# A change to a kernel

A Trainium2 kernel in Tile for eight cores. Each change is traced through the code before it is run; then its result is given, and at the end why.

## The inputs

From the reference program:

~~~python
kernel_name = 'mk_xattn_seq_d2_seqx_r2_433d2f'
~~~

The reference program's inputs, by name, type and shape, before any split over the cores:

~~~text
x: bfloat16 [4, 1024, 512]
ctx_1024: bfloat16 [4, 1024, 512]
L0_xattn_Wq1: bfloat16 [16, 512, 32]
L0_xattn_Wk1: bfloat16 [16, 512, 32]
L0_xattn_Wv1: bfloat16 [16, 512, 32]
L0_xattn_Wq2: bfloat16 [16, 512, 32]
L0_xattn_Wk2: bfloat16 [16, 512, 32]
L0_xattn_Wv2: bfloat16 [16, 512, 32]
L0_xattn_ln1_g: bfloat16 [512]
L0_xattn_ln1_b: bfloat16 [512]
L0_xattn_ln2_g: bfloat16 [512]
L0_xattn_ln2_b: bfloat16 [512]
L0_xattn_ln3_g: bfloat16 [512]
L0_xattn_ln3_b: bfloat16 [512]
L0_xattn_fc1_w: bfloat16 [512, 512]
L0_xattn_fc1_b: bfloat16 [512]
L0_xattn_fc2_w: bfloat16 [512, 512]
L0_xattn_fc2_b: bfloat16 [512]
~~~

## The kernel

This version passes the check below.

~~~python
import numpy as np
import ml_dtypes
import concourse.bass as bass
import concourse.tile as tile
from concourse import mybir
from concourse.masks import make_identity
BF = mybir.dt.bfloat16
F32 = mybir.dt.float32
ALU = mybir.AluOpType
ACTF = mybir.ActivationFunctionType
AX = mybir.AxisListType
H, D, DK, S, B = 16, 512, 32, 1024, 4
EPS = 1e-5
NPT = 18
PVLAG = 8
GROUPS = [list(range(8))]
SCALE = 1.0 / np.sqrt(32.0)
def input_shard_spec():
    four = (("core_a", "core_b"), None, None)
    return {"x": four, "ctx_1024": four}
def _consts():
    p = np.arange(128)
    a = p % 64
    i = np.arange(64)
    diag = np.zeros((2, 128, 64), np.float32)
    tidx = np.zeros((2, 128, 8), np.float32)
    for c in range(2):
        lim = np.where(p < 64, 0, c - 1)
        diag[c] = (a[:, None] <= i[None, :] + lim[:, None])
        off = np.where(p < 64, c, 1 - c)
        tidx[c] = 128 * np.arange(8)[None, :] + 2 * a[:, None] + off[:, None]
    tidx2 = np.zeros((128, 8), np.float32)
    for cp in range(2):
        for m in range(4):
            tidx2[:, cp * 4 + m] = 256 * m + 2 * p + cp
    return diag.astype(ml_dtypes.bfloat16), tidx, tidx2
def kernel(tc, ins, outs):
    nc = tc.nc
    x, ctx = ins["x"], ins["ctx_1024"]
    W = {k: ins["L0_xattn_" + k] for k in (
        "Wq1", "Wk1", "Wv1", "Wq2", "Wk2", "Wv2", "ln1_g", "ln1_b", "ln2_g", "ln2_b",
        "ln3_g", "ln3_b", "fc1_w", "fc1_b", "fc2_w", "fc2_b")}
    out = outs[0]
    pid = nc.partition_id()
    par = nc.snap(pid % 2)
    bat = nc.snap(pid // 2)
    diag_np, tidx_np, tidx2_np = _consts()
    diag_d = nc.inline_tensor(diag_np, name="diagc")
    tidx_d = nc.inline_tensor(tidx_np, name="tidxc")
    tidx2_d = nc.inline_tensor(tidx2_np, name="tidx2c")
    from contextlib import ExitStack
    PE, ACT, DVE, POOL = (mybir.EngineType.PE, mybir.EngineType.Activation,
                          mybir.EngineType.DVE, mybir.EngineType.Pool)
    with ExitStack() as es:
        cp = es.enter_context(tc.tile_pool(name="const", bufs=1))
        big = es.enter_context(tc.tile_pool(name="big", bufs=1))
        stg = es.enter_context(tc.tile_pool(name="stg", bufs=3))
        ptp = es.enter_context(tc.tile_pool(name="pt", bufs=NPT))
        wk = es.enter_context(tc.tile_pool(name="wk", bufs=2))
        sm = es.enter_context(tc.tile_pool(name="sm", bufs=3))
        psp = es.enter_context(tc.tile_pool(name="ps", bufs=1, space=bass.MemoryType.PSUM))
        es.enter_context(tc.manual_schedule(engines={PE, ACT, DVE, POOL}))
        def bank(b, shape, dtype=F32):
            two = int(np.prod(shape[1:])) * (2 if dtype == BF else 4) > 2048
            return psp.tile(shape, dtype, name="bk%d%s" % (b, "w" if two else ""), offset=2048 * b)
        x_sb = big.tile([128, 8, D], BF, name="x_sb", tag="A")
        xv = x[0].rearrange("(j p two) d -> two p j d", p=64, two=2)
        nc.sync.dma_start(out=x_sb[0:64, :, :], in_=xv[bass.ds(par, 1)].squeeze(0))
        nc.scalar.dma_start(out=x_sb[64:128, :, :], in_=xv[bass.ds(1 - par, 1)].squeeze(0))
        def load_w(name, eng, pool, parts=((0, 16),)):
            t = pool.tile([128, H, 4, DK], BF, name="wst" if pool is stg else "w_" + name)
            wv = W[name].rearrange("h (p j) k -> p h (j k)", p=128)
            for a, b in parts:
                eng.dma_start(out=t[:, a:b].rearrange("p h j k -> p h (j k)"), in_=wv[:, a:b])
            return t
        def relayout(dst, src, h0, h1):
            nc.vector.tensor_copy(dst[:, :, 32 * h0:32 * h1].rearrange("p j (h k) -> p h j k", k=32), src[:, h0:h1])
        wk1n = load_w("Wk1", nc.sync, stg, ((0, 4), (4, 16)))
        wq1n = load_w("Wq1", nc.scalar, stg, ((0, 4), (4, 16)))
        wv1 = load_w("Wv1", nc.sync, big)
        x0T = cp.tile([128, 4], BF, name="x0T")
        nc.scalar.dma_start(out=x0T[:], in_=x[0, 0].rearrange("(p j) -> p j", p=128))
        diag = cp.tile([128, 64], BF, name="diag")
        nc.scalar.dma_start(out=diag[:], in_=diag_d[bass.ds(par, 1)].squeeze(0))
        tidx = cp.tile([128, 8], F32, name="tidx")
        nc.scalar.dma_start(out=tidx[:], in_=tidx_d[bass.ds(par, 1)].squeeze(0))
        xo = big.tile([128, 4, D], BF, name="xo")
        xov = x[0].rearrange("(m p two) d -> two p m d", p=128, two=2)
        nc.sync.dma_start(out=xo[:], in_=xov[bass.ds(par, 1)].squeeze(0))
        ctx_sb = big.tile([128, 2, 4, D], BF, name="ctx_sb")
        cv = ctx[0].rearrange("(m p two) d -> two p m d", p=128, two=2)
        for c in range(2):
            nc.sync.dma_start(out=ctx_sb[:, c], in_=cv[c])
        wk2n = load_w("Wk2", nc.sync, stg)
        wv2 = load_w("Wv2", nc.sync, big)
        wq2n = load_w("Wq2", nc.sync, stg)
        fcn = []
        for nme in ("fc1_w", "fc2_w"):
            t = stg.tile([128, 4, D], BF, name="wst")
            nc.sync.dma_start(out=t[:], in_=W[nme].rearrange("(c p) i -> p c i", p=128))
            fcn.append(t)
        tidx2 = cp.tile([128, 8], F32, name="tidx2")
        nc.sync.dma_start(out=tidx2[:], in_=tidx2_d[:, :])
        b1 = cp.tile([128, 4], BF, name="b1")
        nc.sync.dma_start(out=b1[:], in_=W["fc1_b"].rearrange("(c p) -> p c", p=128))
        bc = {}
        for nme in ("ln1_g", "ln1_b", "ln2_g", "ln2_b", "fc2_b", "ln3_g", "ln3_b"):
            t = cp.tile([128, D], BF, name="bc_" + nme)
            nc.sync.dma_start(out=t[:], in_=W[nme][:].partition_broadcast(128))
            bc[nme] = t
        ident = cp.tile([128, 128], BF, name="ident")
        make_identity(nc, ident[:])
        ones = cp.tile([128, 128], BF, name="ones")
        nc.vector.memset(ones[:], 1.0)
        mhalf = cp.tile([128, 1], F32, name="mhalf")
        nc.vector.memset(mhalf[:], -0.5)
        b1f = cp.tile([128, 4], F32, name="b1f")
        def vcopy(o, i):
            nc.vector.tensor_copy(o, i)
        def acopy(o, i):
            nc.scalar.copy(o, i)
        K1T = big.tile([128, 4, S], BF, name="K1T", tag="B")
        Q1T = big.tile([128, 4, 512], BF, name="Q1T")
        V1 = big.tile([128, 8, H, 33], BF, name="V1", tag="C")
        xT = big.tile([128, 4, S], BF, name="xT", tag="E")
        wk1 = big.tile([128, 4, H * DK], BF, name="wk1")
        wq1 = big.tile([128, 4, H * DK], BF, name="wq1")
        wk2 = big.tile([128, 4, H * DK], BF, name="wk2")
        wq2 = big.tile([128, 4, H * DK], BF, name="wq2")
        ctxT = big.tile([128, 4, S], BF, name="ctxT")
        dnx = [0]
        def dn(shape, dtype=F32):
            dnx[0] ^= 1
            return bank(6 + dnx[0], shape, dtype)
        def own_cols(k):
            return xT[:, k, :].rearrange("p (j two i) -> p j two i", two=2, i=64)[:, :, 0, :]
        def projT(dst, w, chunk, rhs_of_k, cpy, b=None):
            ps = dn([128, 512]) if b is None else bank(b, [128, 512])
            for k in range(4):
                nc.tensor.matmul(ps[:], w[:, k, 128 * chunk:128 * chunk + 128], rhs_of_k(k),
                                 start=(k == 0), stop=(k == 3))
            cpy(dst, ps[:])
        def k1_half(chunk, half, cpy=vcopy, b=None):
            projT(K1T[:, chunk, half * 512:(half + 1) * 512], wk1, chunk,
                  lambda k: xT[:, k, half * 512:(half + 1) * 512], cpy, b)
        def q1_all(chunk, cpy=vcopy, b=None):
            projT(Q1T[:, chunk, :], wq1, chunk, own_cols, cpy, b)
        def vproj(dst, w, src, t, cpy=vcopy, b=None):
            ps = dn([128, 512]) if b is None else bank(b, [128, 512])
            for k in range(4):
                nc.tensor.matmul(ps[:], src[:, k, t * 128:(t + 1) * 128], w[:, :, k, :], start=(k == 0), stop=(k == 3))
            cpy(dst[:, t, :, 0:32], ps[:].rearrange("p (h k) -> p h k", h=H))
        def block_q0(q0, name):
            bd = cp.tile([128, 4, 4], BF, name="bd_" + name)
            nc.vector.memset(bd[:], 0.0)
            for j in range(4):
                vcopy(bd[32 * j:32 * j + 32, :, j], q0[32 * j:32 * j + 32, :])
            return bd
        def row0_energy(ps, KT, bd, chs):
            for t in range(8):
                for i, ch in enumerate(chs):
                    nc.tensor.matmul(ps[:, t, 4 * i:4 * i + 4], KT[:, ch, t * 128:(t + 1) * 128],
                                     bd[:, ch, :], start=True, stop=True)
        def row0_count(ps, n, m1):
            nz = sm.tile([128, 8, H], F32, name="nz")[:, :, 0:n]
            nc.vector.tensor_scalar(nz, ps[:], 0.0, None, op0=ALU.not_equal)
            if m1 is not None:
                nc.vector.tensor_tensor(nz, nz, m1.unsqueeze(2).broadcast_to([128, 8, n]), op=ALU.mult)
            cnt = sm.tile([128, H], F32, name="cnt")[:, 0:n]
            nc.vector.tensor_reduce(cnt, nz.rearrange("p t h -> p h t"), axis=AX.X, op=ALU.add)
            cntb = sm.tile([128, H], BF, name="cntb")[:, 0:n]
            vcopy(cntb, cnt)
            return cntb
        def allsum(cntb, n, b=None):
            pl = dn([128, n]) if b is None else bank(b, [128, n])
            nc.tensor.matmul(pl[:], ones[:], cntb, start=True, stop=True)
            return pl
        def len_mask(pl, n, tix):
            ln = sm.tile([128, H], F32, name="ln")[:, 0:n]
            vcopy(ln, pl[:])
            vm = sm.tile([128, 8, H], F32, name="vm")[:, :, 0:n]
            nc.vector.tensor_tensor(vm, tix[:].unsqueeze(2).broadcast_to([128, 8, n]),
                                    ln.unsqueeze(1).broadcast_to([128, 8, n]), op=ALU.is_lt)
            return vm
        def mask_v(V, vm, h0, n):
            nc.gpsimd.tensor_tensor(V[:, :, h0:h0 + n, :], V[:, :, h0:h0 + n, :],
                                    vm.unsqueeze(3).broadcast_to([128, 8, n, 33]), op=ALU.mult)
        nc.gpsimd.memset(V1[:, :, :, 32], 1.0)
        for k in range(4):
            ps = bank((6, 7, 4, 5)[k], [128, S], BF)
            for j in range(8):
                nc.tensor.transpose(ps[:, j * 128:(j + 1) * 128], x_sb[:, j, k::4], ident[:])
            (acopy if k % 2 else vcopy)(xT[:, k, :], ps[:])
        relayout(wk1, wk1n, 0, 4)
        relayout(wq1, wq1n, 0, 4)
        k1_half(0, 0, acopy, 6)
        k1_half(0, 1, acopy, 4)
        q1_all(0, vcopy, 7)
        q0ps = bank(5, [128, 4])
        q0 = cp.tile([128, 4], BF, name="q0")
        bd1 = [None]
        relayout(wk1, wk1n, 4, 16)
        relayout(wq1, wq1n, 4, 16)
        m0 = cp.tile([128, 4], F32, name="m0")
        def do_q0():
            for ch in range(4):
                for k in range(4):
                    nc.tensor.matmul(q0ps[:, ch:ch + 1], wq1[:, k, 128 * ch:128 * ch + 128], x0T[:, k:k + 1],
                                     start=(k == 0), stop=(k == 3))
            vcopy(q0[:], q0ps[:])
            bd1[0] = block_q0(q0, "q1")
        def mask1_chain(ch):
            ps = dn([128, 8, 4])
            row0_energy(ps, K1T, bd1[0], [ch])
            cb = row0_count(ps, 4, None)
            yield
            pl = allsum(cb, 4)
            vm = len_mask(pl, 4, tidx)
            mask_v(V1, vm, 4 * ch, 4)
            yield
        def kq_gen(ch):
            for half in range(2):
                k1_half(ch, half)
                yield
            q1_all(ch)
            yield
            yield from mask1_chain(ch)
        def ctx_gen():
            for k in range(4):
                ps = dn([128, S], BF)
                for j in range(8):
                    nc.tensor.transpose(ps[:, j * 128:(j + 1) * 128], ctx_sb[:, j // 4, j % 4, k::4], ident[:])
                vcopy(ctxT[:, k, :], ps[:])
                if k == 1:
                    relayout(wk2, wk2n, 0, 16)
                yield
        K2T_box = []
        def k2_gen():
            K2T = big.tile([128, 4, S], BF, name="K2T", tag="A")
            K2T_box.append(K2T)
            for ch in range(4):
                for half in range(2):
                    projT(K2T[:, ch, half * 512:(half + 1) * 512], wk2, ch,
                          lambda k: ctxT[:, k, half * 512:(half + 1) * 512], vcopy)
                    yield
        fT = [big.tile([128, 4, D], BF, name="fT%d" % n) for n in range(2)]
        def fc_gen():
            relayout(wq2, wq2n, 0, 16)
            vcopy(b1f[:], b1[:])
            for n in range(2):
                for i in range(4):
                    ps = dn([128, 512], BF)
                    for o in range(4):
                        nc.tensor.transpose(ps[:, o * 128:(o + 1) * 128], fcn[n][:, o, i * 128:(i + 1) * 128], ident[:])
                    vcopy(fT[n][:, i, :], ps[:])
                    if i % 2:
                        yield
        def v1_gen():
            for t in range(8):
                vproj(V1, wv1, xT, t)
                if t == 3:
                    do_q0()
                yield
            yield from mask1_chain(0)
            nc.vector.tensor_reduce(m0[:], xo[:], axis=AX.X, op=ALU.max, apply_absolute_value=True)
            nc.vector.tensor_scalar(m0[:], m0[:], 0.0, None, op0=ALU.is_gt)
        def chain(*gs):
            for g in gs:
                yield from g
        def step(g, n=1):
            for _ in range(n):
                if next(g, "end") == "end":
                    return False
            return True
        z1 = big.tile([128, 4, D], F32, name="z1")
        Dall = big.tile([128, 2, 4, H], F32, name="Dall")
        pend = []
        pvt = {}
        def burst1(ch, j):
            w = 512 - 64 * j
            tiles = [bank(2 * p, [128, 2, 512]) for p in range(2)]
            for r in range(4):
                nc.tensor.matmul(tiles[r // 2][:, r % 2, 0:w], K1T[32 * r:32 * r + 32, ch, j * 128:(j + 1) * 128],
                                 Q1T[32 * r:32 * r + 32, ch, 64 * j:512], start=True, stop=True)
            pts = []
            for p in range(2):
                pt = ptp.tile([128, 2, 512], BF, name="pt")
                nc.scalar.activation(pt[:, :, 64 * j:512], tiles[p][:, :, 0:w], ACTF.Exp, scale=SCALE)
                nc.gpsimd.tensor_tensor(pt[:, :, 64 * j:64 * j + 64], pt[:, :, 64 * j:64 * j + 64],
                                        diag[:].unsqueeze(1).broadcast_to([128, 2, 64]), op=ALU.mult)
                if j % 2:
                    nc.gpsimd.memset(pt[:, :, 64 * j - 64:64 * j], 0.0)
                pts.append(pt)
            pend.append((ch, j, pts))
        def pv1(ch, j, pts):
            for p in range(2):
                if j == 0:
                    pvt[p] = bank(4 + p, [128, 4, 2, 33])
                pv = pvt[p]
                for m in range(j // 2, 4):
                    for h in range(2):
                        nc.tensor.matmul(pv[:, m, h, :], pts[p][:, h, m * 128:(m + 1) * 128],
                                         V1[:, j, 4 * ch + 2 * p + h, :],
                                         start=(j == 0 and m == 0 and h == 0), stop=(j == 7 and h == 1),
                                         skip_group_check=True)
            if j == 7:
                for p in range(2):
                    h0 = 4 * ch + 2 * p
                    pv = pvt[p]
                    vcopy(Dall[:, 0, :, h0:h0 + 2], pv[:, :, :, 32])
                    ri = sm.tile([128, 4, 2], F32, name="ri")
                    nc.vector.reciprocal(ri[:], Dall[:, 0, :, h0:h0 + 2])
                    nc.vector.tensor_tensor(ri[:], ri[:], m0[:].unsqueeze(2).broadcast_to([128, 4, 2]), op=ALU.mult)
                    nc.vector.tensor_tensor(
                        z1[:, :, 32 * h0:32 * h0 + 64].rearrange("p m (h k) -> p m h k", h=2),
                        pv[:, :, :, 0:32], ri[:].unsqueeze(3).broadcast_to([128, 4, 2, 32]), op=ALU.mult)
                c0 = 128 * ch
                eng = nc.vector if ch == 3 else nc.gpsimd
                eng.tensor_tensor(z1[:, :, c0:c0 + 128], z1[:, :, c0:c0 + 128], xo[:, :, c0:c0 + 128], op=ALU.add)
        bg = chain(v1_gen(), kq_gen(1), kq_gen(2), ctx_gen(), kq_gen(3), k2_gen(), fc_gen())
        counts = [3, 3, 3, 3, 2, 2, 2, 2] + [1] * 24
        need = 10 + 5 + 5 + 4 + 5 + 8 + 4 + 1
        done = sum(counts)
        LAG1 = 5
        for sl in range(32):
            burst1(sl // 8, sl % 8)
            n = counts[sl] + (1 if sl >= 8 and (sl - 8) < need - done else 0)
            step(bg, n)
            if len(pend) > LAG1:
                pv1(*pend.pop(0))
        while step(bg):
            pass
        while pend:
            pv1(*pend.pop(0))
        K2T = K2T_box[0]
        def ln_stats(y):
            st = sm.tile([128, 6], F32, name="st")
            nc.vector.bn_stats(st[:], y)
            mv = sm.tile([128, 2], F32, name="mv")
            nc.vector.bn_aggr(mv[:], st[:])
            nc.vector.tensor_scalar(mv[:, 1:2], mv[:, 1:2], EPS, None, op0=ALU.add)
            rs = sm.tile([128, 1], F32, name="rs")
            nc.gpsimd.tensor_tensor(rs[:], mv[:, 1:2], mhalf[:], op=ALU.pow)
            return mv, rs
        def ln_apply(o, y, mv, rs, g, b):
            nc.vector.scalar_tensor_tensor(y, y, mv[:, 0:1], bc[g][:], op0=ALU.subtract, op1=ALU.mult)
            nc.vector.scalar_tensor_tensor(o, y, rs[:], bc[b][:], op0=ALU.mult, op1=ALU.add)
        def transpose4(src_bf, strided, b):
            ps = bank(b, [128, 512], BF)
            for k in range(4):
                s = src_bf[:, k::4] if strided else src_bf[:, k * 128:(k + 1) * 128]
                nc.tensor.transpose(ps[:, k * 128:(k + 1) * 128], s, ident[:])
            return ps
        x1b = big.tile([128, 4, D], BF, name="x1b")
        mine = cp.tile([128, 8], BF, name="mine")
        m1o = cp.tile([128, 4], F32, name="m1o")
        Q2T = big.tile([128, 4, 512], BF, name="Q2T")
        V2 = big.tile([128, 8, H, 33], BF, name="V2", tag="E")
        nc.gpsimd.memset(V2[:, :, :, 32], 1.0)
        absj = wk.tile([128, D], BF, name="absj")
        def ln1(m):
            mv, rs = ln_stats(z1[:, m, :])
            ln_apply(x1b[:, m, :], z1[:, m, :], mv, rs, "ln1_g", "ln1_b")
            nc.scalar.activation(absj[:], x1b[:, m, :], ACTF.Abs, accum_out=m1o[:, m:m + 1])
        def q2_trans(m):
            ps = transpose4(x1b[:, m, :], True, 7)
            xt = wk.tile([128, 4, 128], BF, name="xt")
            acopy(xt[:], ps[:].rearrange("p (k t) -> p k t", k=4))
            return xt
        def q2_proj(m, xt):
            ps = bank(7, [128, 512])
            for ch in range(4):
                for k in range(4):
                    nc.tensor.matmul(ps[:, ch * 128:(ch + 1) * 128], wq2[:, k, 128 * ch:128 * ch + 128], xt[:, k, :],
                                     start=(k == 0), stop=(k == 3))
            acopy(Q2T[:, :, m * 128:(m + 1) * 128], ps[:].rearrange("p (c t) -> p c t", c=4))
        ln1(0)
        vproj(V2, wv2, ctxT, 0, acopy, 6)
        vproj(V2, wv2, ctxT, 1, acopy, 7)
        vproj(V2, wv2, ctxT, 2, acopy, 6)
        xt_ = q2_trans(0)
        ln1(1)
        vproj(V2, wv2, ctxT, 3, acopy, 6)
        q2_proj(0, xt_)
        extra = cp.tile([128, H], F32, name="extra")
        every = cp.tile([128, 8, 8], BF, name="every")
        def bubble_gen():
            ln1(2)
            xt = q2_trans(1)
            yield
            vproj(V2, wv2, ctxT, 4, vcopy, 6)
            q2_proj(1, xt)
            ln1(3)
            yield
            xt = q2_trans(2)
            vproj(V2, wv2, ctxT, 5, vcopy, 6)
            yield
            q2_proj(2, xt)
            nc.vector.tensor_scalar(m1o[:], m1o[:], 0.0, None, op0=ALU.is_gt)
            vcopy(mine[:, 0:4], m1o[:])
            vcopy(mine[:, 4:8], Q2T[:, :, 0])
            with tc.collective(replica_groups=GROUPS, shared_outs=[every[:]], sems=1) as cc:
                (recv,) = cc.sems
                inc = cc.remote_dma_broadcast_einops(every[:], mine[:], remote_sem=recv, repeat="R p f -> S p R f")
                cc.wait_inc(recv, inc, acquire=[every[:]])
            yield
            xt = q2_trans(3)
            vproj(V2, wv2, ctxT, 6, vcopy, 6)
            yield
            q2_proj(3, xt)
            vproj(V2, wv2, ctxT, 7, vcopy, 6)
            yield
            sel = cp.tile([128, 2, 8], BF, name="sel")
            vcopy(sel[:], every[:].rearrange("p (b c) f -> p b c f", c=2)[:, bass.ds(bat, 1)].squeeze(1))
            m1k = cp.tile([128, 8], F32, name="m1k")
            vcopy(m1k[:].rearrange("p (c m) -> p c m", c=2), sel[:, :, 0:4])
            bd2 = block_q0(sel[:, 0, 4:8], "q2")
            yield
            ps = bank(7, [128, 8, H])
            row0_energy(ps, K2T, bd2, range(4))
            cb = row0_count(ps, H, m1k[:])
            pl = allsum(cb, H, 6)
            vm2 = len_mask(pl, H, tidx2)
            kv = sm.tile([128, 8, H], F32, name="kv")
            nc.vector.tensor_tensor(kv[:], vm2, m1k[:].unsqueeze(2).broadcast_to([128, 8, H]), op=ALU.mult)
            for ch in range(4):
                mask_v(V2, kv[:, :, 4 * ch:4 * ch + 4], 4 * ch, 4)
            ex = sm.tile([128, 8, H], F32, name="ex")
            nc.vector.tensor_tensor(ex[:], vm2, kv[:], op=ALU.subtract)
            exc = sm.tile([128, H], F32, name="exc")
            nc.vector.tensor_reduce(exc[:], ex[:].rearrange("p t h -> p h t"), axis=AX.X, op=ALU.add)
            excb = sm.tile([128, H], BF, name="excb")
            vcopy(excb[:], exc[:])
            pse = allsum(excb[:], H, 7)
            vcopy(extra[:], pse[:])
            yield
        scr = [0]
        def next_sc(shape):
            t = bank(2 * (scr[0] % 3), shape)
            scr[0] += 1
            return t
        z2s = {}
        pv2t = [None]
        def burst2(m, ch, half, mid):
            tiles = [next_sc([128, 2, 4, 128]) for _ in range(2)]
            for tt in range(4):
                t = half * 4 + tt
                for r in range(4):
                    nc.tensor.matmul(tiles[r // 2][:, r % 2, tt, :], K2T[32 * r:32 * r + 32, ch, t * 128:(t + 1) * 128],
                                     Q2T[32 * r:32 * r + 32, ch, m * 128:(m + 1) * 128], start=True, stop=True)
            pts = []
            for p in range(2):
                pt = ptp.tile([128, 2, 4, 128], BF, name="pt")
                nc.scalar.activation(pt[:], tiles[p][:], ACTF.Exp, scale=SCALE)
                pts.append(pt)
                if p == 0:
                    for f in mid:
                        f()
            pend.append((m, ch, half, pts))
        def pv2(m, ch, half, pts):
            if ch % 2 == 0 and half == 0:
                pv2t[0] = bank(6, [128, 8, 33])
            pv = pv2t[0]
            for r in range(4):
                for tt in range(4):
                    t = half * 4 + tt
                    hh = 4 * (ch % 2) + r
                    nc.tensor.matmul(pv[:, hh, :], pts[r // 2][:, r % 2, tt, :], V2[:, t, 4 * ch + r, :],
                                     start=(hh == 0 and t == 0), stop=(t == 7), skip_group_check=True)
            if ch % 2 == 1 and half == 1:
                oc = ch // 2
                if oc == 0:
                    z2s[m] = wk.tile([128, D], F32, name="z2")
                z2 = z2s[m]
                po = wk.tile([128, 8, 33], F32, name="po")
                vcopy(po[:], pv[:])
                dsl = Dall[:, 1, m, 8 * oc:8 * oc + 8]
                nc.vector.tensor_tensor(dsl, po[:, :, 32], extra[:, 8 * oc:8 * oc + 8], op=ALU.add)
                ri = sm.tile([128, 8], F32, name="ri2")
                nc.vector.reciprocal(ri[:], dsl)
                nc.vector.tensor_scalar(ri[:], ri[:], m1o[:, m:m + 1], None, op0=ALU.mult)
                zz = z2[:, 256 * oc:256 * oc + 256]
                nc.vector.tensor_tensor(zz.rearrange("p (h k) -> p h k", h=8),
                                        po[:, :, 0:32], ri[:].unsqueeze(2).broadcast_to([128, 8, 32]), op=ALU.mult)
                nc.gpsimd.tensor_tensor(zz, zz, x1b[:, m, 256 * oc:256 * oc + 256], op=ALU.add)
                if oc == 1:
                    chains.append(post(m))
        chains = []
        mids = []
        gas = [big.tile([128, 8, D], BF, name="ga%d" % i, tag="BC"[i % 2]) for i in range(4)]
        def post(m):
            z2 = z2s[m]
            mv, rs = ln_stats(z2[:])
            x2 = wk.tile([128, D], BF, name="x2")
            ln_apply(x2[:], z2[:], mv, rs, "ln2_g", "ln2_b")
            yield
            x2b = wk.tile([128, D], BF, name="x2b")
            nc.gpsimd.tensor_scalar(x2b[:], bc["fc2_b"][:], m0[:, m:m + 1], None, op0=ALU.mult)
            nc.gpsimd.tensor_tensor(x2b[:], x2b[:], x2[:], op=ALU.add)
            yield
            ps = transpose4(x2, False, 7)
            xt = wk.tile([128, 4, 128], BF, name="xt")
            vcopy(xt[:], ps[:].rearrange("p (k t) -> p k t", k=4))
            yield
            ps = bank(7, [128, 512])
            for o in range(4):
                for i in range(4):
                    nc.tensor.matmul(ps[:, o * 128:(o + 1) * 128], fT[0][:, i, o * 128:(o + 1) * 128], xt[:, i, :],
                                     start=(i == 0), stop=(i == 3))
            hT = wk.tile([128, 4, 128], BF, name="hT")
            nc.vector.tensor_tensor(hT[:], ps[:].rearrange("p (o t) -> p o t", o=4),
                                    b1f[:].unsqueeze(2).broadcast_to([128, 4, 128]), op=ALU.add)
            nc.vector.tensor_scalar(hT[:], hT[:], 0.0, None, op0=ALU.max)
            yield
            ps2 = bank(7, [128, 512])
            for o in range(4):
                nc.tensor.matmul(ps2[:], hT[:, o, :], fT[1][:, o, :], start=(o == 0), stop=(o == 3))
            y3 = wk.tile([128, D], F32, name="y3")
            nc.vector.scalar_tensor_tensor(y3[:], ps2[:], m0[:, m:m + 1], x2b[:], op0=ALU.mult, op1=ALU.add)
            mv, rs = ln_stats(y3[:])
            x3 = wk.tile([128, D], BF, name="x3")
            ln_apply(x3[:], y3[:], mv, rs, "ln3_g", "ln3_b")
            yield
            yield
            ps = transpose4(x3, True, 7)
            xt3 = wk.tile([128, 4, 128], BF, name="xt3")
            vcopy(xt3[:], ps[:].rearrange("p (k t) -> p k t", k=4))
            yield
            s1 = next_sc([128, S])
            nm2 = sm.tile([128, 2], F32, name="nm2")
            for half in range(2):
                for k in range(4):
                    nc.tensor.matmul(s1[:, half * 512:(half + 1) * 512], xt3[:, k, :],
                                     ctxT[:, k, half * 512:(half + 1) * 512], start=(k == 0), stop=(k == 3))
            nm = sm.tile([128, 1], F32, name="nm")
            nc.vector.tensor_reduce(nm[:], s1[:], axis=AX.X, op=ALU.max, negate=True)
            pr = wk.tile([128, S], BF, name="pr")
            rsum = sm.tile([128, 1], F32, name="rsum")
            mids.append(lambda: nc.scalar.activation(pr[:], s1[:], ACTF.Exp, bias=nm[:], accum_out=rsum[:]))
            yield
            yield
            pst = bank(7, [128, S], BF)
            for t in range(8):
                nc.tensor.transpose(pst[:, t * 128:(t + 1) * 128], pr[:, t * 128:(t + 1) * 128], ident[:])
            pT = wk.tile([128, S], BF, name="pT")
            vcopy(pT[:], pst[:])
            yield
            ps3 = bank(7, [128, 512])
            for t in range(8):
                nc.tensor.matmul(ps3[:], pT[:, t * 128:(t + 1) * 128], ctx_sb[:, t // 4, t % 4, :],
                                 start=(t == 0), stop=(t == 7))
            rr = sm.tile([128, 1], F32, name="rr")
            nc.vector.reciprocal(rr[:], rsum[:])
            ob = wk.tile([128, D], BF, name="ob")
            nc.vector.scalar_tensor_tensor(ob[:], ps3[:], rr[:], x3[:], op0=ALU.mult, op1=ALU.add)
            ga = gas[m]
            with tc.collective(replica_groups=GROUPS, shared_outs=[ga[:]], sems=1) as cc:
                (recv,) = cc.sems
                inc = cc.remote_dma_broadcast_einops(ga[:], ob[:], remote_sem=recv, repeat="R p f -> S p R f")
                cc.wait_inc(recv, inc, acquire=[ga[:]])
            nc.sync.dma_start(out=out.rearrange("b (m p c) d -> m p b c d", p=128, c=2)[m],
                              in_=ga[:].rearrange("p (b c) d -> p b c d", c=2))
            yield
        bg = bubble_gen()
        for sl in range(32):
            mid, mids = mids, []
            burst2(sl // 8, (sl % 8) // 2, sl % 2, mid)
            if sl < 9:
                step(bg)
            lag = PVLAG if sl < 10 else max(1, PVLAG - (sl - 9))
            while len(pend) > lag:
                pv2(*pend.pop(0))
            chains = [c for c in chains if step(c)]
        while pend:
            pv2(*pend.pop(0))
        while chains:
            for f in mids:
                f()
            mids = []
            chains = [c for c in chains if step(c)]
~~~

## The check

Each version is built for the chip and then run in the instruction-level simulator with its race detector on. The run must end, and the outputs must be finite and agree with the reference within bounds. A version can fail by a data race, a semaphore race, a deadlock, NaN or inf, wrong values, a read of memory that it has not written, or a refusal by the build. The simulator fills memory that was never written with NaN and refuses most reads of bytes that still belong to an earlier tile. Tile gives a tile its slot at its first write; tiles of one tag take their slots in the order in which the code first writes them, while other ready work may be reordered; a deadlock over slots is found when the kernel is built. The race detector takes semaphore waits and drains, with what follows from them, as order. Queue order serves between TensorE's matmuls and transposes, except in the row-tile case below; on another engine it does not order a compute instruction's write after an earlier compute instruction's read, whatever the distance. It also counts as data races, when nothing orders them, two engines on one PSUM bank and 32-partition quadrant, reads included; two matmuls from different row tiles of one tiling mode into one bank and quadrant; and two Pool instructions in which different Q7 cores both read or both write the same 16 partitions, the cores being counted from each operand's start partition. A wait on an engine's compute instruction covers its earlier compute instructions. Most reads of SBUF or PSUM bytes last written under another tensor's name are refused, padding included.

## Change 1, to the kernel above

~~~diff
--- before.py
+++ after.py
@@ -15,6 +15,7 @@
 PVLAG = 8
 GROUPS = [list(range(8))]
 SCALE = 1.0 / np.sqrt(32.0)
+SAFE_LO, SAFE_HI = 1e-25, 1e30
 def input_shard_spec():
     four = (("core_a", "core_b"), None, None)
     return {"x": four, "ctx_1024": four}
@@ -33,7 +34,13 @@
     for cp in range(2):
         for m in range(4):
             tidx2[:, cp * 4 + m] = 256 * m + 2 * p + cp
-    return diag.astype(ml_dtypes.bfloat16), tidx, tidx2
+    tkey = np.zeros((3, S), np.float32)
+    tq = np.zeros((2, 128, 4), np.float32)
+    for c in range(2):
+        tkey[c] = tidx[c].T.reshape(-1)
+        tq[c] = 256 * np.arange(4)[None, :] + 2 * p[:, None] + c
+    tkey[2] = tidx2.T.reshape(-1)
+    return diag.astype(ml_dtypes.bfloat16), tidx, tidx2, tkey, tq
 def kernel(tc, ins, outs):
     nc = tc.nc
     x, ctx = ins["x"], ins["ctx_1024"]
@@ -44,10 +51,12 @@
     pid = nc.partition_id()
     par = nc.snap(pid % 2)
     bat = nc.snap(pid // 2)
-    diag_np, tidx_np, tidx2_np = _consts()
+    diag_np, tidx_np, tidx2_np, tkey_np, tq_np = _consts()
     diag_d = nc.inline_tensor(diag_np, name="diagc")
     tidx_d = nc.inline_tensor(tidx_np, name="tidxc")
     tidx2_d = nc.inline_tensor(tidx2_np, name="tidx2c")
+    tkey_d = nc.inline_tensor(tkey_np, name="tkeyc")
+    tq_d = nc.inline_tensor(tq_np, name="tqc")
     from contextlib import ExitStack
     PE, ACT, DVE, POOL = (mybir.EngineType.PE, mybir.EngineType.Activation,
                           mybir.EngineType.DVE, mybir.EngineType.Pool)
@@ -119,12 +128,13 @@
             nc.vector.tensor_copy(o, i)
         def acopy(o, i):
             nc.scalar.copy(o, i)
-        K1T = big.tile([128, 4, S], BF, name="K1T", tag="B")
+        K1T = big.tile([128, 4, S], BF, name="K1T")
         Q1T = big.tile([128, 4, 512], BF, name="Q1T")
-        V1 = big.tile([128, 8, H, 33], BF, name="V1", tag="C")
+        V1 = big.tile([128, 8, H, 33], BF, name="V1")
         xT = big.tile([128, 4, S], BF, name="xT", tag="E")
-        wk1 = big.tile([128, 4, H * DK], BF, name="wk1")
-        wq1 = big.tile([128, 4, H * DK], BF, name="wq1")
+        wkq1 = big.tile([128, 2, 4, H * DK], BF, name="wkq1", tag="B")
+        wk1, wq1 = wkq1[:, 0], wkq1[:, 1]
+        lens = cp.tile([128, 2, H], F32, name="lens")
         wk2 = big.tile([128, 4, H * DK], BF, name="wk2")
         wq2 = big.tile([128, 4, H * DK], BF, name="wq2")
         ctxT = big.tile([128, 4, S], BF, name="ctxT")
@@ -175,8 +185,7 @@
             pl = dn([128, n]) if b is None else bank(b, [128, n])
             nc.tensor.matmul(pl[:], ones[:], cntb, start=True, stop=True)
             return pl
-        def len_mask(pl, n, tix):
-            ln = sm.tile([128, H], F32, name="ln")[:, 0:n]
+        def len_mask(pl, n, tix, ln):
             vcopy(ln, pl[:])
             vm = sm.tile([128, 8, H], F32, name="vm")[:, :, 0:n]
             nc.vector.tensor_tensor(vm, tix[:].unsqueeze(2).broadcast_to([128, 8, n]),
@@ -215,7 +224,7 @@
             cb = row0_count(ps, 4, None)
             yield
             pl = allsum(cb, 4)
-            vm = len_mask(pl, 4, tidx)
+            vm = len_mask(pl, 4, tidx, lens[:, 0, 4 * ch:4 * ch + 4])
             mask_v(V1, vm, 4 * ch, 4)
             yield
         def kq_gen(ch):
@@ -272,7 +281,7 @@
                 if next(g, "end") == "end":
                     return False
             return True
-        z1 = big.tile([128, 4, D], F32, name="z1")
+        z1 = big.tile([128, 4, D], F32, name="z1", tag="C")
         Dall = big.tile([128, 2, 4, H], F32, name="Dall")
         pend = []
         pvt = {}
@@ -358,7 +367,7 @@
         V2 = big.tile([128, 8, H, 33], BF, name="V2", tag="E")
         nc.gpsimd.memset(V2[:, :, :, 32], 1.0)
         absj = wk.tile([128, D], BF, name="absj")
-        def ln1(m):
+        def ln1(m, z1=z1):
             mv, rs = ln_stats(z1[:, m, :])
             ln_apply(x1b[:, m, :], z1[:, m, :], mv, rs, "ln1_g", "ln1_b")
             nc.scalar.activation(absj[:], x1b[:, m, :], ACTF.Abs, accum_out=m1o[:, m:m + 1])
@@ -384,18 +393,8 @@
         q2_proj(0, xt_)
         extra = cp.tile([128, H], F32, name="extra")
         every = cp.tile([128, 8, 8], BF, name="every")
-        def bubble_gen():
-            ln1(2)
-            xt = q2_trans(1)
-            yield
-            vproj(V2, wv2, ctxT, 4, vcopy, 6)
-            q2_proj(1, xt)
-            ln1(3)
-            yield
-            xt = q2_trans(2)
-            vproj(V2, wv2, ctxT, 5, vcopy, 6)
-            yield
-            q2_proj(2, xt)
+        m1k = cp.tile([128, 8], F32, name="m1k")
+        def share_row0():
             nc.vector.tensor_scalar(m1o[:], m1o[:], 0.0, None, op0=ALU.is_gt)
             vcopy(mine[:, 0:4], m1o[:])
             vcopy(mine[:, 4:8], Q2T[:, :, 0])
@@ -403,16 +402,9 @@
                 (recv,) = cc.sems
                 inc = cc.remote_dma_broadcast_einops(every[:], mine[:], remote_sem=recv, repeat="R p f -> S p R f")
                 cc.wait_inc(recv, inc, acquire=[every[:]])
-            yield
-            xt = q2_trans(3)
-            vproj(V2, wv2, ctxT, 6, vcopy, 6)
-            yield
-            q2_proj(3, xt)
-            vproj(V2, wv2, ctxT, 7, vcopy, 6)
-            yield
+        def cross_mask_gen():
             sel = cp.tile([128, 2, 8], BF, name="sel")
             vcopy(sel[:], every[:].rearrange("p (b c) f -> p b c f", c=2)[:, bass.ds(bat, 1)].squeeze(1))
-            m1k = cp.tile([128, 8], F32, name="m1k")
             vcopy(m1k[:].rearrange("p (c m) -> p c m", c=2), sel[:, :, 0:4])
             bd2 = block_q0(sel[:, 0, 4:8], "q2")
             yield
@@ -420,7 +412,7 @@
             row0_energy(ps, K2T, bd2, range(4))
             cb = row0_count(ps, H, m1k[:])
             pl = allsum(cb, H, 6)
-            vm2 = len_mask(pl, H, tidx2)
+            vm2 = len_mask(pl, H, tidx2, lens[:, 1, :])
             kv = sm.tile([128, 8, H], F32, name="kv")
             nc.vector.tensor_tensor(kv[:], vm2, m1k[:].unsqueeze(2).broadcast_to([128, 8, H]), op=ALU.mult)
             for ch in range(4):
@@ -434,6 +426,30 @@
             pse = allsum(excb[:], H, 7)
             vcopy(extra[:], pse[:])
             yield
+        def cross_mask():
+            for _ in cross_mask_gen():
+                pass
+        def bubble_gen():
+            ln1(2)
+            xt = q2_trans(1)
+            yield
+            vproj(V2, wv2, ctxT, 4, vcopy, 6)
+            q2_proj(1, xt)
+            ln1(3)
+            yield
+            xt = q2_trans(2)
+            vproj(V2, wv2, ctxT, 5, vcopy, 6)
+            yield
+            q2_proj(2, xt)
+            share_row0()
+            yield
+            xt = q2_trans(3)
+            vproj(V2, wv2, ctxT, 6, vcopy, 6)
+            yield
+            q2_proj(3, xt)
+            vproj(V2, wv2, ctxT, 7, vcopy, 6)
+            yield
+            yield from cross_mask_gen()
         scr = [0]
         def next_sc(shape):
             t = bank(2 * (scr[0] % 3), shape)
@@ -485,6 +501,8 @@
                 nc.gpsimd.tensor_tensor(zz, zz, x1b[:, m, 256 * oc:256 * oc + 256], op=ALU.add)
                 if oc == 1:
                     chains.append(post(m))
+                    if m == 3:
+                        chains.append(flag_gen())
         chains = []
         mids = []
         gas = [big.tile([128, 8, D], BF, name="ga%d" % i, tag="BC"[i % 2]) for i in range(4)]
@@ -560,6 +578,30 @@
                 cc.wait_inc(recv, inc, acquire=[ga[:]])
             nc.sync.dma_start(out=out.rearrange("b (m p c) d -> m p b c d", p=128, c=2)[m],
                               in_=ga[:].rearrange("p (b c) d -> p b c d", c=2))
+            yield
+        flagi = cp.tile([128, 1], mybir.dt.int32, name="flagi")
+        def flag_gen():
+            lo = sm.tile([128, 128], F32, name="lo")
+            dfl = Dall[:].rearrange("p a m h -> p (a m h)")
+            nc.vector.tensor_scalar(lo[:], dfl, SAFE_LO, None, op0=ALU.is_ge)
+            nc.vector.scalar_tensor_tensor(lo[:], dfl, SAFE_HI, lo[:], op0=ALU.is_le, op1=ALU.mult)
+            okm = sm.tile([128, 1], F32, name="okm")
+            nc.vector.tensor_reduce(okm[:], lo[:], axis=AX.X, op=ALU.min)
+            bad = cp.tile([128, 2], BF, name="bad")
+            nc.vector.tensor_scalar(bad[:], okm[:].broadcast_to([128, 2]), 0.5, None, op0=ALU.is_lt)
+            yield
+            bads = cp.tile([128, 8, 2], BF, name="bads")
+            with tc.collective(replica_groups=GROUPS, shared_outs=[bads[:]], sems=1) as cc:
+                (recv,) = cc.sems
+                inc = cc.remote_dma_broadcast_einops(bads[:], bad[:], remote_sem=recv, repeat="R p f -> S p R f")
+                cc.wait_inc(recv, inc, acquire=[bads[:]])
+            yield
+            yield
+            fps = bank(6, [128, 16])
+            nc.tensor.matmul(fps[:], ones[:], bads[:].rearrange("p r f -> p (r f)"), start=True, stop=True)
+            fm = sm.tile([128, 1], F32, name="fm")
+            nc.vector.tensor_reduce(fm[:], fps[:], axis=AX.X, op=ALU.max)
+            vcopy(flagi[:], fm[:])
             yield
         bg = bubble_gen()
         for sl in range(32):
@@ -578,3 +620,77 @@
                 f()
             mids = []
             chains = [c for c in chains if step(c)]
+        def attn_max(e, pen, m, h, KT, QT, V, tkey, lim, mrow, z, mk):
+            ch, r = h // 4, h % 4
+            ps = bank(0, [128, S])
+            for half in range(2):
+                nc.tensor.matmul(ps[:, half * 512:(half + 1) * 512],
+                                 QT[32 * r:32 * r + 32, ch, m * 128:(m + 1) * 128],
+                                 KT[32 * r:32 * r + 32, ch, half * 512:(half + 1) * 512], start=True, stop=True)
+            nc.vector.tensor_scalar(pen[:], tkey[:], lim, -3e38, op0=ALU.is_gt, op1=ALU.mult)
+            if mrow is None:
+                nc.vector.tensor_tensor(e[:], ps[:], pen[:], op=ALU.add)
+            else:
+                nc.vector.tensor_tensor(e[:], ps[:], mrow[:], op=ALU.mult)
+                nc.vector.tensor_tensor(e[:], e[:], pen[:], op=ALU.add)
+            nm = sm.tile([128, 1], F32, name="nm")
+            nc.vector.tensor_reduce(nm[:], e[:], axis=AX.X, op=ALU.max, negate=True)
+            nc.vector.tensor_scalar(nm[:], nm[:], float(SCALE), None, op0=ALU.mult)
+            P = ptp.tile([128, S], BF, name="pt")
+            den = sm.tile([128, 1], F32, name="rsum")
+            nc.scalar.activation(P[:], e[:], ACTF.Exp, bias=nm[:], scale=SCALE, accum_out=den[:])
+            pst = bank(7, [128, S], BF)
+            for t in range(8):
+                nc.tensor.transpose(pst[:, t * 128:(t + 1) * 128], P[:, t * 128:(t + 1) * 128], ident[:])
+            PT = ptp.tile([128, S], BF, name="pt")
+            vcopy(PT[:], pst[:])
+            po = bank(6, [128, 33])
+            for t in range(8):
+                nc.tensor.matmul(po[:], PT[:, t * 128:(t + 1) * 128], V[:, t, h, :], start=(t == 0), stop=(t == 7))
+            nc.vector.reciprocal(den[:], den[:])
+            nc.vector.tensor_scalar(z[:, 32 * h:32 * h + 32], po[:, 0:32], den[:], mk[:, m:m + 1],
+                                    op0=ALU.mult, op1=ALU.mult)
+        flag = nc.values_load(flagi[0:1, 0:1], min_val=0, max_val=128)
+        with tc.If(flag > 0):
+            lenm = sm.tile([128, 2, H], F32, name="lenm")
+            tq = sm.tile([128, 4], F32, name="tq")
+            nc.sync.dma_start(out=tq[:], in_=tq_d[bass.ds(par, 1)].squeeze(0))
+            tkey = stg.tile([128, S], F32, name="wst")
+            pen = stg.tile([128, S], F32, name="wst")
+            mrow = stg.tile([128, S], F32, name="wst")
+            e = big.tile([128, S], F32, name="e_max", tag="B")
+            nc.sync.dma_start(out=tkey[:], in_=tkey_d[bass.ds(par, 1), :].squeeze(0).partition_broadcast(128))
+            nc.vector.tensor_scalar(lenm[:, 0, :], lens[:, 0, :], -1.0, None, op0=ALU.add)
+            z1 = big.tile([128, 4, D], F32, name="z1", tag="C")
+            for m in range(4):
+                for h in range(H):
+                    lim = sm.tile([128, 1], F32, name="nm1")
+                    nc.vector.tensor_tensor(lim[:], tq[:, m:m + 1], lenm[:, 0, h:h + 1], op=ALU.min)
+                    attn_max(e, pen, m, h, K1T, Q1T, V1, tkey, lim[:], None, z1[:, m, :], m0)
+                nc.vector.tensor_tensor(z1[:, m, :], z1[:, m, :], xo[:, m, :], op=ALU.add)
+            for m in range(4):
+                ln1(m, z1)
+                q2_proj(m, q2_trans(m))
+            share_row0()
+            cross_mask()
+            ps = bank(0, [128, S])
+            for t in range(8):
+                dg = wk.tile([128, 128], BF, name="dg")
+                nc.vector.tensor_scalar(dg[:], ident[:], m1k[:, t:t + 1], None, op0=ALU.mult)
+                nc.tensor.matmul(ps[:, t * 128:(t + 1) * 128], ones[:], dg[:], start=True, stop=True)
+            vcopy(mrow[:], ps[:])
+            for t in range(8):
+                vproj(V2, wv2, ctxT, t, vcopy, 4)
+            nc.vector.tensor_tensor(V2[:, :, :, 0:32], V2[:, :, :, 0:32],
+                                    m1k[:].unsqueeze(2).unsqueeze(3).broadcast_to([128, 8, H, 32]), op=ALU.mult)
+            nc.sync.dma_start(out=tkey[:], in_=tkey_d[2, :].partition_broadcast(128))
+            nc.vector.tensor_scalar(lenm[:, 1, :], lens[:, 1, :], -1.0, None, op0=ALU.add)
+            for m in range(4):
+                z2s[m] = wk.tile([128, D], F32, name="z2")
+                for h in range(H):
+                    attn_max(e, pen, m, h, K2T, Q2T, V2, tkey, lenm[:, 1, h:h + 1], mrow, z2s[m], m1o)
+                nc.vector.tensor_tensor(z2s[m][:], z2s[m][:], x1b[:, m, :], op=ALU.add)
+                g = post(m)
+                while step(g):
+                    while mids:
+                        mids.pop(0)()
~~~

### Trace

1. The diff, hunk by hunk.
 - Constants: `SAFE_LO, SAFE_HI`; `tkey` [3,1024] and `tq` [2,128,4] are added as inline DRAM tensors.
 - `K1T` leaves tag B and `V1` leaves tag C. `wk1, wq1` become the halves of `wkq1` [128,2,4,512], tag B. `lens` is new in `cp`.
 - `len_mask` takes its `ln` destination. `mask1_chain` passes a slice of `lens`.
 - `z1` takes tag C. `ln1` gets a default `z1` argument.
 - `bubble_gen` is split into `share_row0`, `cross_mask_gen` and the rest. `m1k` moves outward.
 - `flag_gen` is new: `lo`, `okm`, `bad`, `bads`, a collective, bank 6 and `flagi`. It is appended after `post(3)`.
 - `attn_max` is new: banks 0/1, 7 and 6, with tags `pt`, `nm`, `rsum`.
 - `tc.If(flag > 0)` is new: tags `lenm`, `tq`, `wst`, B (`e_max`), C (second `z1`), `nm1`, `dg`. It calls `share_row0`, `cross_mask` and `post(m)` again.

2. Space, in bytes per partition.
 - `big`: A 8192, wv1 4096, xo 4096, ctx_sb 8192, wv2 4096, K1T 8192, Q1T 4096, V1 8448, E 8448, B 8192, wk2 4096, wq2 4096, ctxT 8192, fT 8192, C 8192, Dall 512, x1b 4096, Q2T 4096. Sum 107520.
 - `stg` is 3·4096 = 12288, and `pt` is 18·2048 = 36864.
 - `wk` is 2·17696 = 35392, with `dg` at 256. `sm` is 3·3296 = 9888. `cp` is 8672.
 - Total 210624. The Trainium skill gives about 208 KiB usable, so about 2,200 bytes remain. Moving K1T and V1 out is paid for by moving `wkq1` and `z1` in.

3. Does the new `wkq1` layout serve its readers? `wkq1[:, 0]` is [128,4,512]. `relayout` writes `dst[:, :, 32*h0:32*h1]`, first 0:128 and then 128:512, and `projT` reads `w[:, k, 128*chunk:...]`. Both halves are written before chunks 1 to 3 are read. Shapes match.

4. `lens`: can a column be read unwritten? `lens[:, 0, 4*ch:4*ch+4]` is written for ch 0 to 3 by the four `mask1_chain` calls, and `lens[:, 1, :]` by `cross_mask_gen`. The fallback reads come later, under the same name. Every column has a writer.

5. `flag_gen` reads all of `Dall`, 2·4·16 = 128 values.
 - Half 0 is written by `pv1` at j == 7 for each ch and p. Half 1 is written for m = 0..3 and oc = 0,1, the last in the same `pv2` call that appends `flag_gen`.
 - `fps` in bank 6 comes after the final `pv2`, since that call is the last entry of `pend`.
 - Every rank receives all eight `bads` and sums them over partitions, so `flagi` is equal on all cores and lies in 0..128, agreeing with `max_val=128`. All cores take the same branch, so the fallback's collectives are not entered by a subset.

6. `attn_max` operands.
 - The K=32 matmuls take QT and KT from the same 32r partitions.
 - `ps` [128,1024] fp32 is two banks, and each matmul output is one bank.
 - VectorE takes one PSUM input per instruction (`ps` with `pen`, `ps` with `mrow`). Both pointer scalars in the last `tensor_scalar` are fp32.
 - `pst` is 2048 bytes, one bank. These operands are legal by the printed lines.

7. Tag B with bufs=1, in order of first write:
 - `wkq1`: the first relayouts.
 - `gas[0]`: the collective in `post(0)` of the main path.
 - `gas[2]`: the collective in `post(2)` of the main path.
 - `e_max`: `attn_max` in the fallback.

 `wkq1` is last read by `q1_all(3)`, long before `gas[0]` is written, so that handover is clean. Before the change, `gas[0]` was last read by the output DMA of `post(0)`, so `gas[2]` could follow.

8. Does anything touch `gas[0]` after `gas[2]` takes the slot?
 - The fallback ends with `g = post(m)` for m = 0..3. The body of `post` says `ga = gas[m]`, broadcasts into `ga[:]`, then reads `ga[:]` in `nc.sync.dma_start(out=out...)`.
 - `gas` is the list built once, before `post`, by `gas = [big.tile(... tag="BC"[i % 2]) for i in range(4)]`. The `If` body makes a new `e` and a new `z1`, but no new `gas`.
 - So `gas[0]` gains accessors inside the `If`, after the main path's `post(2)` has written `gas[2]`.

9. Consequence for the slot. A tile is released only after all its accessors, and B has a single slot.
 - The first write of `gas[2]` waits for the release of `gas[0]`.
 - That release waits for the output DMA of the fallback's `post(0)`, which lies inside the `If`.
 - The `If` is reached only after the main path has finished, because `flagi` is loaded after the chains drain and the compute engines run in manual order. The main path includes the write of `gas[2]`. The wait closes on itself.

10. Tag C shows the same: `z1`, `gas[1]`, `gas[3]`, second `z1`.
 - `gas[3]` waits for `gas[1]`, which the fallback's `post(1)` still uses.
 - The second `z1` waits for `gas[3]`, which the fallback's `post(3)` still uses, after that `z1` has fed `ln1`.
 - `e_max` likewise waits for `gas[2]`, whose user `post(2)` comes after `attn_max` calls that write `e`.

11. Could the branch not being taken save it? With ordinary denominators `flagi` is 0 and the body is skipped at run time. The accessors are recorded while the kernel is traced, though, so slot assignment meets the cycle during the build whatever the data.

12. Other reused names. `z2s[m]` gets a new `wk` tile. `sel` and `bd_q2` are created anew by the second `cross_mask_gen`, after the first pair's readers. `tkey`, `pen`, `mrow` fill the three `wst` slots, whose earlier holders were consumed in phase one. K1T, Q1T, V1, K2T, V2, ctxT, ctx_sb and fT are never displaced. Only the `gas` tiles are used beyond their rotation.

13. Weighing: the `gas` cycle is met at build on every schedule and before any value is computed. The remaining new accesses raised no fault. The forecast is a slot deadlock found at build.

Verdict before the run: it deadlocks (chance of passing: 7 in 100).

### Result

The version deadlocked.

~~~text
concourse.bass_interp.DeadlockException: Deadlock detected!
Tile ga2_1515 (needed by I-3350, InstRemoteDMABroadcastHostgenTriggerAnt from kernel.py::575) is waiting for a slot of tag 'B' of pool 'big' (bufs=1); all of that tag's slots are held by ga0_1513.
If the tiles on a line above must be live at the same time, raise bufs= for their tag or give some of them another tag.
Core 0, ins I-3351, InstRegisterAlu from kernel.py::575 deadlocked waiting for instruction I-3350, InstRemoteDMABroadcastHostgenTriggerAnt from kernel.py::575 to start in instruction I-3351
Core 0, ins I-3352, InstRemoteDMABroadcastHostgenTriggerAnt from kernel.py::577 deadlocked waiting for instruction I-3350, InstRemoteDMABroadcastHostgenTriggerAnt from kernel.py::575 to complete in instruction I-3352
Core 0, ins I-3352, InstRemoteDMABroadcastHostgenTriggerAnt from kernel.py::577 deadlocked waiting for instruction I-3351, InstRegisterAlu from kernel.py::575 to start in instruction I-3352
Core 0, ins I-3353, InstRemoteWaitInc from kernel.py::578 deadlocked waiting for instruction I-3352, InstRemoteDMABroadcastHostgenTriggerAnt from kernel.py::577 to complete in instruction I-3353
Core 0, ins I-3353, InstRemoteWaitInc from kernel.py::578 deadlocked waiting for instruction I-3350, InstRemoteDMABroadcastHostgenTriggerAnt from kernel.py::575 to start in instruction I-3353
Core 0, ins I-3354, InstDMACopy from kernel.py::579 deadlocked waiting for instruction I-3353, InstRemoteWaitInc from kernel.py::578 to complete in instruction I-3354
Core 0, ins I-3400, InstTensorTensor from kernel.py::352 deadlocked waiting for instruction I-3353, InstRemoteWaitInc from kernel.py::578 to start in instruction I-3400
Core 0, ins I-3403, InstTensorScalarPtr from kernel.py::356 deadlocked waiting for instruction I-3400, InstTensorTensor from kernel.py::352 to complete in instruction I-3403
[cut]
~~~

## Trying a fix

Steps 8 to 10 found this fault. `ga2_1515`, needed by I-3350 at line 575, cannot have the one slot of tag 'B', because `ga0_1513` is kept live by the fallback's `post(0)`. A repair needs fresh gather tiles there, in a tag whose holder is dead by then: C, since B still carries `e`.

~~~diff
--- before.py
+++ after.py
@@ -501,5 +501,5 @@
                 nc.gpsimd.tensor_tensor(zz, zz, x1b[:, m, 256 * oc:256 * oc + 256], op=ALU.add)
                 if oc == 1:
-                    chains.append(post(m))
+                    chains.append(post(m, gas[m]))
                     if m == 3:
                         chains.append(flag_gen())
@@ -507,5 +507,5 @@
         mids = []
         gas = [big.tile([128, 8, D], BF, name="ga%d" % i, tag="BC"[i % 2]) for i in range(4)]
-        def post(m):
+        def post(m, ga):
             z2 = z2s[m]
             mv, rs = ln_stats(z2[:])
@@ -572,5 +572,4 @@
             ob = wk.tile([128, D], BF, name="ob")
             nc.vector.scalar_tensor_tensor(ob[:], ps3[:], rr[:], x3[:], op0=ALU.mult, op1=ALU.add)
-            ga = gas[m]
             with tc.collective(replica_groups=GROUPS, shared_outs=[ga[:]], sems=1) as cc:
                 (recv,) = cc.sems
@@ -691,5 +690,5 @@
                     attn_max(e, pen, m, h, K2T, Q2T, V2, tkey, lenm[:, 1, h:h + 1], mrow, z2s[m], m1o)
                 nc.vector.tensor_tensor(z2s[m][:], z2s[m][:], x1b[:, m, :], op=ALU.add)
-                g = post(m)
+                g = post(m, big.tile([128, 8, D], BF, name="gf%d" % m, tag="C"))
                 while step(g):
                     while mids:
~~~

Tag B then runs `wkq1`, `gas[0]`, `gas[2]`, `e_max`. Tag C runs `z1`, `gas[1]`, `gas[3]`, the second `z1`, then four fallback tiles, each released by its output DMA before the next. The second `z1` is last used by `ln1(3, z1)`. Each new tile takes 8192 bytes, the slot's present size, so the total stays 210624. The risk is a fault that the build had not reached: collectives inside the `If`, or the flag's path. The cycle itself should be gone. Chance of passing: 72 in 100.

The patched version passed the check.

The run confirms that the build no longer meets the slot cycle and that the outputs agree; it was not on a chip. The patch cures the fault: the main path keeps its four `gas` tiles, and each fallback `post` gets its own. It gives up the alternation of two slots in the fallback, where each gather waits for the previous output DMA. The result does not show that the fallback's arithmetic was executed.

## Why change 1 failed

The rule that decides the case is Tile's release: a slot is freed only after all accessors of its tile, and uses inside an `If` count because its body is traced whether or not the branch is taken. The message shows this wait for a slot at the build. Before the change `post` was called once for each `m`, so the last access of `gas[0]` was its main-path output DMA, which came before the first write of `gas[2]`.

On a chip. The build stops while the instructions are being ordered, so no program exists and nothing reaches a chip.

The trace in hindsight. The forecast was right. Steps 7 to 9 decided it and hold.

The failing run settles tag B only; the cycle on tag C in step 10 was not reported in the lines printed. The patched version has neither, since the fallback no longer touches a tile of `gas`.

To carry over. When a change adds a later use of a tile made beforehand, for example by calling a function a second time, count the tiles of its tag: if there are more of them than slots, the added use can keep the slot from the tile that is to follow, and the build deadlocks where that use itself has to wait for the following tile's first write, directly or through other work, and no other slot of the tag can come free.
